# A change to a kernel

A Trainium2 kernel in raw Bass. Each change is traced through the code before it is run; then its result is given, and at the end why.

## The inputs

From the reference program:

~~~python
kernel_name = 'mk_xattn_ffn_d1_seqx_r8_f7d8eb'
~~~

The reference program's inputs, by name, type and shape:

~~~text
x: float32 [32, 56, 128]
ctx_1024: float32 [32, 1500, 128]
mask_BxSxS2_bf1: bool [32, 56, 1500]
L0_xattn_Wk: float32 [128, 128]
L0_xattn_bk: float32 [128]
L0_xattn_Wq: float32 [128, 128]
L0_xattn_bq: float32 [128]
L0_xattn_Wv: float32 [128, 128]
L0_xattn_bv: float32 [128]
L0_xattn_Wo: float32 [128, 128]
L0_xattn_bo: float32 [128]
L0_ffn_gate_w: float32 [128, 8]
L0_ffn_gate_b: float32 [8]
L0_ffn_w1: float32 [8, 128, 512]
L0_ffn_b1: float32 [8, 512]
L0_ffn_w2: float32 [8, 512, 128]
L0_ffn_b2: float32 [8, 128]
~~~

## The kernel

This version passes the check below. Parts that the changes do not touch are left out, as marked.

~~~python
from contextlib import ExitStack
import numpy as np
import concourse.bass as bass
from concourse import mybir
B, S, S2, D = 32, 56, 1500, 128
H, HD = 16, 8
E, FF, TOP_K = 8, 512, 2
CAP = int(1.25 * B * S / E)
SLOT_TILES, SLOT_TILE = 3, 96
SLOTS = SLOT_TILE * SLOT_TILES
PAD = 64
PAIRS = B // 2
GP = 2
GROUPS = PAIRS // GP
GT = GP * 2 * PAD
UNITS = 2 * PAIRS
KEYS = S + 1
HP = H // 2
# ... lines 19 to 35 stand in the diff
WQK = WQK_TOKEN + PAIRS
WVO_GATE, WVO_GB, WVO_BO = 2 * D, 2 * D + E, 2 * D + E + GP * E
WVO = WVO_BO + D
SCALE = float(1.0 / np.sqrt(np.float32(HD)))
def act_order():
    uses = [("k", 0), ("norm", 0), ("q", 0), ("norm", 1), ("qk", 1)]
# ... lines 42 to 54 left out
def wait(eng, sem, value):
    if value <= 0:
        return
    eng.wait_ge(sem, value)
def hold(eng, passed):
    eng.sem_inc(passed, 1)
def build(nc, x, ctx_t, ctx, mask, wqk, wvo, consts_b, w1, b1, w2, b2, out):
    f32, bf16, i32, u8 = mybir.dt.float32, mybir.dt.bfloat16, mybir.dt.int32, mybir.dt.uint8
    ALU, ACT, X = mybir.AluOpType, mybir.ActivationFunctionType, mybir.AxisListType.X
    add, sub, mult = ALU.add, ALU.subtract, ALU.mult
    with ExitStack() as stack:
        def sb(name, shape, dt=f32):
            return stack.enter_context(nc.sbuf_tensor(name, shape, dt))
        def sem(name):
            return stack.enter_context(nc.semaphore(name))
# ... lines 70 to 75 stand in the diff
        cb = sb("cb", [128, CB], bf16)
        ident_b, before, valid = cb[:, 0:128], cb[:, CB_BEFORE:CB_BEFORE + 128], cb[:, CB_VALID:CB_VALID + 128]
        causal, base_row, one_row_b = cb[:, CB_CAUSAL:CB_CAUSAL + S], cb[0:1, CB_BASE:CB_BASE + GP * E], cb[0:1, CB_ONE:CB]
        wqk_s = sb("wqk_s", [128, WQK])
        bk_s, bv_s = wqk_s[:, 2 * D + 1:2 * D + 2], wqk_s[:, 2 * D + 2:2 * D + 3]
        last_slot, head_of = wqk_s[:, WQK_LAST:WQK_LAST + E], wqk_s[:, WQK_HEAD:WQK_HEAD + HALF]
        expert_no, token = wqk_s[:, WQK_EXPERT:WQK_EXPERT + E], wqk_s[:, WQK_TOKEN:WQK]
        bqs = sb("bqs", [128, 1])
        minus_half, minus_one = sb("minus_half", [128, GP]), sb("minus_one", [128, GP])
        one_row = sb("one_row", [1, 128])
        wvo_s = sb("wvo_s", [128, WVO])
        bo_s = wvo_s[:, WVO_BO:WVO]
        b1_s = sb("b1_s", [128, E, FC])
        b2_s = sb("b2_s", [128, E, D])
        xs = sb("xs", [128, PAIRS, D])
        x2 = sb("x2", [128, PAIRS, D])
        ctxT = sb("ctxT", [128, B, 2, PAD])
        m8 = sb("m8", [128, PAIRS, S], u8)
        mc = sb("mc", [128, PAIRS, S], bf16)
        some = sb("some", [128, PAIRS], bf16)
        bias = sb("bias", [128, PAIRS, PAD], bf16)
        rows_kept = sb("rows_kept", [1, 1])
        all_gone = sb("all_gone", [1, 1], i32)
        key_sum = sb("key_sum", [128, D])
        keys_c = sb("keys_c", [128, KCH, D])
# ... lines 101 to 107 stand in the diff
        keys = [sb(f"keys{i}", [128, GT]) for i in range(2)]
        head_keys = [sb(f"head_keys{i}", [128, HALF, GT]) for i in range(2)]
        vals = [sb(f"vals{i}", [128, 2 * GP, HP, VW]) for i in range(2)]
        row_max = sb("row_max", [128, GP, H])
        probs = [sb(f"probs{p}", [128, H, PAD]) for p in range(GP)]
# ... lines 113 to 116 left out
        stat2, mv2 = sb("stat2", [128, GP, 6]), [sb(f"mv2_{i}", [128, GP, 2]) for i in range(2)]
        ve2, rs2 = sb("ve2", [128, GP]), sb("rs2", [128, GP])
        rec = [sb(f"rec{i}", [128, GP, REC]) for i in range(RECS)]
        xn2T = sb("xn2T", [128, GT])
        top = sb("top", [128, GP, E])
        top_i = sb("top_i", [128, GP, E], mybir.dt.uint32)
# ... lines 123 to 130 left out
        slot_i = [sb(f"slot_i{i}", [128, TOP_K, GP], i32) for i in range(2)]
        w1_s = sb("w1_s", [128, E, FF])
        w2_s = sb("w2_s", [128, E, FC, D])
        xg = sb("xg", [SLOT_TILE, E, SLOT_TILES, REC])
        xgT = [sb(f"xgT{i}", [128, SLOTS]) for i in range(2)]
        hid = [sb(f"hid{i}", [128, FC, SLOTS]) for i in range(2)]
# ... lines 137 to 174 stand in the diff
            return ring_b[RING[kind, t] % 2]
        def filled(kind, t):
            return RING[kind, t] + 1
        def post(kind, t):
            return post_b[POST[kind, t] % 2]
        def posted(kind, t):
            return POST[kind, t] + 1
        def tile_in(sems, t):
            return sems[min(t, 2)]
        def keys_copied(t):
            return 16 * H * len(range(2 if t % 2 == 0 else 1, t + 1, 2))
        def down(e, t):
# ... lines 187 to 192 stand in the diff
            sp.dma_start(ctxT[:, 0:2 * GP], ctx_t[:, 0:2 * GP]).then_inc(ctx_in[0], 16)
            sp.dma_start(xs[:, GP:2 * GP, :], x[:, GP:2 * GP, :]).then_inc(x_in[1], 16)
            sp.dma_start(ctxT[:, 2 * GP:4 * GP], ctx_t[:, 2 * GP:4 * GP]).then_inc(ctx_in[1], 16)
            sp.dma_start(xs[:, 2 * GP:, :], x[:, 2 * GP:, :]).then_inc(x_in[2], 16)
            sp.dma_start(ctxT[:, 4 * GP:], ctx_t[:, 4 * GP:]).then_inc(ctx_in[2], 16)
            def spread_keys(t):
                sp.wait_ge(ring_ev, filled("qk", t))
                wait(sp, score_d, GP * (t - 1))
                if t == 1:
                    sp.wait_ge(heads_clear, 1)
                for half in range(2):
                    for h in range(HALF):
                        rows = slice(PAD * half + HD * h, PAD * half + HD * (h + 1))
# ... lines 206 to 222 stand in the diff
            gp.memset(ident[:], 0.0).then_inc(const_step, 1)
            gp.memset(minus_half[:], -0.5).then_inc(const_step, 1)
            pool.wait_ge(const_step, 2)
            gp.affine_select(out=ident[:], in_=ident[:], compare_op=ALU.not_equal, fill=1.0, base=0,
                             pattern=[[-1, 128]], channel_multiplier=1).then_inc(ident_done, 1)
            gp.memset(minus_one[:], -1.0).then_inc(const_step, 1)
            gp.memset(mean[:], 0.0).then_inc(const_step, 1)
            gp.memset(earlier[:], 0.0).then_inc(earlier_d, 1)
            for i in range(2):
                gp.memset(vals[i][:], 0.0).then_inc(vals_clear, 1)
            def power1(t):
# ... lines 234 to 247 stand in the diff
                with pool.If(flag > 0):
                    gp.memset(key_sum[:], 0.0).then_inc(slow_step, 1)
                    quarters = ctx.rearrange("b (w c k) d -> (b w) c k d", w=KQ, k=KCH)
                    with pool.Fori(0, N_KCH) as c:
                        pool.wait_ge(slow_step, c * KCH + 1)
                        pool.dma_start(keys_c[:], quarters[:, c]).then_inc(slow_dma, 16)
                        pool.wait_ge(slow_dma, c * 16 + 16)
                        hold(pool, passed["pool"])
                        with pool.Fori(0, KCH) as k:
                            pool.wait_ge(slow_step, c * KCH + k + 1)
                            gp.tensor_tensor(key_sum[:], key_sum[:], keys_c[:, k, :], add).then_inc(slow_step, 1)
                    pool.wait_ge(slow_step, N_KCH * KCH + 1)
                    pool.dma_start(sums_d, key_sum[:]).then_inc(slow_dma, 16)
                    pool.wait_ge(slow_dma, 16 * N_KCH + 16)
                    pool.dma_start(quarter[:], sums_d.rearrange("(b w) d -> b w d", w=KQ)).then_inc(slow_dma, 16)
                    pool.wait_ge(slow_dma, 16 * N_KCH + 32)
                    for w in range(KQ):
                        gp.tensor_tensor(mean[:], mean[:], quarter[:, w, :], add).then_inc(slow_step, 1)
                        pool.wait_ge(slow_step, N_KCH * KCH + 2 + w)
# ... lines 267 to 279 stand in the diff
                wait(pool, xn2_d, GP * t)
                gp.tensor_tensor(rs2[:], ve2[:], minus_half[:], ALU.pow).then_inc(rs2_d, 1)
            def weigh(t):
                pool.wait_ge(onehot_d, t + 1)
                pool.wait_ge(ratio_d, t + 1)
                wait(pool, weigh_d, t)
                gp.tensor_scalar(den[:], ratio[:], 1.0, None, add).then_inc(weigh_step, 1)
                pool.wait_ge(weigh_step, 4 * t + 1)
                gp.tensor_tensor(weight[:, 0, :], den[:], minus_one[:], ALU.pow).then_inc(weigh_step, 1)
                pool.wait_ge(weigh_step, 4 * t + 2)
                gp.tensor_tensor(weight[:, 1, :], weight[:, 0, :], ratio[:], mult).then_inc(weigh_step, 1)
                pool.wait_ge(weigh_step, 4 * t + 3)
                gp.tensor_tensor(shares[:], onehot[:], weight[:].unsqueeze(3).broadcast_to([128, TOP_K, GP, E]), mult)\
                    .then_inc(weigh_step, 1)
                pool.wait_ge(weigh_step, 4 * t + 4)
                gp.tensor_tensor(rec[t % RECS][:, :, WEIGHT:WEIGHT + E], shares[:, 0], shares[:, 1], add).then_inc(weigh_d, 1)
            def count(t):
                pool.wait_ge(post_d, posted("rank", t))
                for p in range(GP):
                    pool.wait_ge(earlier_d, GP * t + p + 1)
# ... lines 300 to 305 stand in the diff
                hold(pool, passed["pool"])
                if t == 0:
                    pool.wait_ge(slots_cleared, 16)
                for p in range(GP):
                    for k in range(TOP_K):
                        gp.indirect_dma_start(
# ... lines 312 to 363 stand in the diff
        def _(act):
            sc = nc.scalar
            act.dma_start(wqk_s[:], wqk).then_inc(wqk_in, 16)
# ... lines 367 to 372 stand in the diff
                return sc.activation(queries[t % 2][:], ring(kind, t)[:, 0:GT], ACT.Identity, bias=bqs[:], scale=SCALE)
            def empty_keys(kind, t, first):
                act.wait_ge(ring_d, filled(kind, t))
                if t >= 3:
# ... lines 377 to 382 stand in the diff
            def empty_qk(t):
                empty_queries("qk", t)
                empty_keys("qk", t, GT).then_inc(ring_ev, 1)
            def empty_norm(t):
                act.wait_ge(ring_d, filled("norm", t))
                if t:
                    act.wait_ge(ring_d, filled("qk" if t > 1 else "q", t - 1))
                sc.activation(xnT[:], ring("norm", t)[:, 0:GT], ACT.Copy).then_inc(ring_ev, 1)
            def empty_v(t):
# ... lines 392 to 396 left out
                for j in range(2):
                    half = slice(PAD * j, PAD * (j + 1))
                    last = sc.activation(vals[t % 2][half, :, :, (HD + 1) * j:(HD + 1) * j + HD],
# ... lines 400 to 412 left out
            def exponential(u):
                if not 0 <= u < UNITS:
                    return
                act.wait_ge(sub_d, u + 1)
                heads = probs[u // 2 % GP][:, HALF * (u % 2):HALF * (u % 2 + 1), 0:KEYS]
                sc.activation(heads, heads, ACT.Exp).then_inc(exp_d, 1)
            def evacuate(u):
# ... lines 420 to 423 left out
                if n >= 2:
                    act.wait_ge(post_d, posted("mix", n - 2))
                sc.activation(probsT[n % GP][:, 4 * i:4 * i + 4, :].rearrange("a h q -> a (h q)"), probT_b[i][:],
                              ACT.Copy).then_inc(probT_ev, 1)
            def ratios(t):
                act.wait_ge(gap_d, t + 1)
                wait(act, weigh_d, t)
# ... lines 431 to 443 stand in the diff
                evacuate(4 * (g - 1) + 3)
                if 0 <= g + 2 < GROUPS:
                    empty_qk(g + 2)
                if 0 <= g - 2 < GROUPS:
                    empty_moe(g - 2)
                if 0 <= g + 3 < GROUPS:
                    empty_norm(g + 3)
                exponential(4 * g + 2)
                evacuate(4 * g)
                if 0 <= g - 1 < GROUPS:
                    empty_y(g - 1)
                if 0 <= g - 2 < GROUPS:
                    ratios(g - 2)
# ... lines 457 to 467 stand in the diff
                    act.dma_start(w1_s[:], w1v).then_inc(w1_in, 16)
                if g == 3:
                    act.dma_start(w2_s[:], w2v).then_inc(w2_in, 16)
            act.wait_ge(wb_in, 32)
            def expert(e, i):
                act.wait_ge(xgT_d, e + 1)
                sc.activation(xgT[i][:], bank[4 + i][:, 0:SLOTS], ACT.Copy).then_inc(xgT_ev, 1)
                for f in (0, 2):
                    act.wait_ge(up_d, FC * e + f + 1)
                    sc.activation(hid[i][:, f, :], bank[f][:, 0:SLOTS], ACT.Relu, bias=b1_s[:, e, f:f + 1])\
# ... lines 478 to 483 stand in the diff
            def stats(first, tiles, stat, mv, stat_d, mv_d, done):
                for p in range(GP):
                    ve.bn_stats(stat[:, p, :], tiles[:, first + p, :]).then_inc(stat_d, 1)
                dve.wait_ge(stat_d, done + GP)
                hold(dve, passed["dve"])
                for p in range(GP):
                    ve.bn_aggr(mv[:, p, :], stat[:, p, :]).then_inc(mv_d, 1)
# ... lines 491 to 533 stand in the diff
                n, i = u // 2, u % 2
                p = n % GP
                heads = score_b[i][:].rearrange("q (h k) -> q h k", k=PAD)[:, :, 0:KEYS]
                rows = row_max[:, p, HALF * i:HALF * (i + 1)]
                dve.wait_ge(score_d, n + 1)
                ve.reduce_max(rows, heads, X).then_inc(max_d, 1)
                wait(dve, probT_d, u - 3)
                dve.wait_ge(max_d, u + 1)
                ve.tensor_tensor(probs[p][:, HALF * i:HALF * (i + 1), 0:KEYS], heads,
                                 rows.unsqueeze(2).broadcast_to([128, HALF, KEYS]), sub).then_inc(sub_d, 1)
            def divide(n):
# ... lines 545 to 549 left out
                if t:
                    dve.wait_ge(ring_d, filled("y", t - 1))
                ve.tensor_tensor(y[:, p, :].rearrange("q (h d) -> q h d", d=HD), heads[:, :, 0:HD],
                                 rden[:, p, :].unsqueeze(2).broadcast_to([128, H, HD]), mult).then_inc(post_read, 1)
            def residual(t):
                dve.wait_ge(xbo_d, t + 1)
                dve.wait_ge(post_d, posted("wo", t))
# ... lines 557 to 567 stand in the diff
                hold(dve, passed["dve"])
                for p in range(GP):
                    ve.max(top[:, p, :], gates[:, E * p:E * (p + 1)]).then_inc(top_d, 1)
                dve.wait_ge(top_d, GP * (t + 1))
                hold(dve, passed["dve"])
                for p in range(GP):
                    last = ve.max_index(top_i[:, p, :], top[:, p, :], gates[:, E * p:E * (p + 1)])
                last.then_inc(post_read, 1)
# ... lines 576 to 581 stand in the diff
                                 .broadcast_to([128, TOP_K, GP, E]), ALU.is_equal).then_inc(onehot_d, 1)
                dve.wait_ge(onehot_d, t + 1)
                wait(dve, earlier_d, GP * t + 1)
                ve.tensor_tensor(taken[:], onehot[:, 0], onehot[:, 1], add).then_inc(taken_d, 1)
            def slots(t):
                dve.wait_ge(post_d, posted("rank", t))
# ... lines 588 to 598 left out
                with nc.allow_low_precision(reason="slots are whole numbers, summed in float32"):
                    ve.reduce_sum(slot_i[t % 2][:], slot_k[:], X).then_inc(slot_d, 1)
            def mean_column(batches, last):
                dve.wait_ge(post_d, posted("mean", 0))
                n = batches.stop - batches.start
                step = ve.tensor_copy(ctxT[:, batches, :, S], post("mean", 0)[:, batches].unsqueeze(2).broadcast_to([128, n, 2]))
                step.then_inc(meanT_ev, 1)
# ... lines 606 to 632 stand in the diff
                    statistics1(g + 3)
                if 0 <= g - 2 < GROUPS:
                    divide(GP * (g - 2) + 1)
                if 0 <= g - 3 < GROUPS:
                    choose(g - 3)
            def expert(e, i):
                for f in (1, 3):
                    dve.wait_ge(up_d, FC * e + f + 1)
# ... lines 641 to 648 stand in the diff
                    .then_inc(b2w_d, 1)
                dve.wait_ge(b2w_d, e + 1)
                for t in range(SLOT_TILES):
                    dve.wait_ge(down_d, SLOT_TILES * e + (t + 1 if e == E - 1 else SLOT_TILES))
                    ve.scalar_tensor_tensor(ow[i][:, t, :], down(e, t), xg[:, e, t, WEIGHT + e:WEIGHT + e + 1], b2w[:, t, :],
                                            mult, add).then_inc(ow_d, 1)
# ... lines 655 to 660 stand in the diff
            def take_ring(kind, t):
                wait(pe, ring_ev, RING[kind, t] - 1)
                return ring(kind, t)
            def take_post(kind, t):
                wait(pe, post_read, POST[kind, t] - 1)
                return post(kind, t)
            def transposes(to, tiles):
                for p in range(GP):
                    last = tr(to[:, 128 * p:128 * (p + 1)], tiles[:, p, 0:D], ident[:])
# ... lines 670 to 673 left out
            def norm(t):
# ... lines 675 to 687 left out
            def values(t):
# ... lines 689 to 692 left out
                for b in range(2 * GP):
                    last = mm(to[:, D * b:D * (b + 1)], ctxT[:, 2 * GP * t + b].rearrange("c j k -> c (j k)"),
# ... lines 695 to 702 left out
            def scores_begin(n):
# ... lines 704 to 708 left out
                if n == GP:
                    pe.wait_ge(bias_late, 1)
                    pe.wait_ge(bias_gone, 1)
                lay_bias(n, 0)
            def scores(n):
                if not 0 <= n < PAIRS:
                    return
                t = n // GP
                if t == 0:
                    pe.wait_ge(ring_ev, filled("q", 0))
                    pe.wait_ge(first_keys_d, n + 1)
                elif n % GP == 0:
                    pe.wait_ge(ring_ev, filled("qk", t))
                    pe.wait_ge(head_keys_in[t % 2], keys_copied(t))
                lay_bias(n, 1)
                for j in range(2):
                    first = 128 * (n % GP) + PAD * j
                    for i in range(2):
                        lanes = slice(HALF * HD * i, HALF * HD * (i + 1))
                        last = mm(score_heads(i)[PAD * j:PAD * (j + 1)], queries[t % 2][lanes, first:first + PAD],
# ... lines 729 to 731 left out
            def transpose_probs(u):
# ... lines 733 to 739 left out
                for h in range(4):
                    hp = 4 * i + h
                    last = tr(probT_b[i][:, 128 * h:128 * (h + 1)],
                              probs[p][:, 2 * hp:2 * hp + 2, :].rearrange("q h k -> q (h k)"), ident[:])
                last.then_inc(probT_d, 1)
            def mix(n):
# ... lines 746 to 751 left out
                for hp in range(HP):
                    for j in range(2):
                        last = mm(to[PAD * j:PAD * (j + 1), VW * hp:VW * (hp + 1)],
# ... lines 755 to 763 left out
            def output(t):
                pe.wait_ge(ring_ev, filled("y", t))
                to = take_post("wo", t)
                for p in range(GP):
                    last = mm(to[:, 128 * p:128 * (p + 1)], yT[:, 128 * p:128 * (p + 1)], wvo_s[:, D:2 * D],
                              start=True, stop=True)
                last.then_inc(post_d, 1)
            def gate(t):
# ... lines 772 to 775 left out
                for p in range(GP):
                    last = mm(to[:, E * p:E * (p + 1)], xn2T[:, 128 * p:128 * (p + 1)],
# ... lines 778 to 833 left out
            def transpose_slots(e, i):
                pe.wait_ge(xg_in[e], 16)
                wait(pe, xgT_ev, e - 1)
                for t in range(SLOT_TILES):
                    last = tr(bank[4 + i][:, SLOT_TILE * t:SLOT_TILE * (t + 1)], xg[:, e, t, 0:D],
                              ident[0:SLOT_TILE, 0:SLOT_TILE])
                last.then_inc(xgT_d, 1)
            def expert(e, i):
# ... lines 842 to 854 left out
                if e < E - 1:
                    for f in range(FC):
                        pe.wait_ge(hid_v if f % 2 else hid_a, 2 * e + 1 + f // 2)
                        for t in range(SLOT_TILES):
                            last = mm(down(e, t), hid[i][:, f, SLOT_TILE * t:SLOT_TILE * (t + 1)], w2_s[:, e, f, :],
# ... lines 860 to 919 left out
~~~

## The check

Each version is built for the chip and then run in the instruction-level simulator with its race detector on. The run must end, and the outputs must be finite and agree with the reference within bounds. A version can fail by a data race, a semaphore race, a deadlock, NaN or inf, wrong values, a read of memory that it has not written, or a refusal by the build. The simulator fills memory that was never written with NaN and refuses most reads of bytes that still belong to an earlier tile.

## Change 1, to the kernel above

~~~diff
--- before.py
+++ after.py
@@ -19,17 +19,17 @@
 HALF = H // 2
 VW = 2 * (HD + 1)
 FC = FF // 128
-WEIGHT, TOKEN = D, D + E
-REC = D + E + 1
+WEIGHT, TOKEN, LOWER = D, D + E, D + E + 1
+REC = D + E + 2
 RECS = 3
-N_OUT = PAIRS * 128
+N_DST = TOP_K * PAIRS * 128
 FAR = 8192.0
 GONE = -1.0e30
-OUT_CHUNKS = [(0, 4), (4, 6), (6, GROUPS)]
+CHUNKS = [(n, 4) for n in range(0, PAIRS, 4)]
 KQ = 4
 KCH = 25
 N_KCH = S2 // KQ // KCH
-WARM_START, WARM_SLOTS = 14, 20
+WARM_START, WARM_SLOTS = 11, 20
 CB_BEFORE, CB_VALID, CB_CAUSAL, CB_BASE, CB_ONE = 128, 256, 384, 384 + S, 384 + S + GP * E
 CB = CB_ONE + 128
 WQK_LAST, WQK_HEAD, WQK_EXPERT, WQK_TOKEN = 2 * D + 3, 2 * D + 3 + E, 2 * D + 3 + E + HALF, 2 * D + 3 + 2 * E + HALF
@@ -70,6 +70,7 @@
         def dram(name, shape, dt=f32):
             return nc.dram_tensor(name, shape, dt, kind="Internal").ap()
         slots_d = dram("slots_d", (E * SLOTS, REC))
+        choice_d = dram("choice_d", (N_DST, D))
         sums_d = dram("sums_d", (KQ * B, D))
         ident = sb("ident", [128, 128])
         warm = sb("warm", [128, 512], bf16)
@@ -101,7 +102,7 @@
         quarter = sb("quarter", [B, KQ, D])
         mean = sb("mean", [B, D])
         stat1, mv1 = sb("stat1", [128, GP, 6]), [sb(f"mv1_{i}", [128, GP, 2]) for i in range(2)]
-        ve1, rs1 = sb("ve1", [128, GP]), sb("rs1", [128, GP])
+        ve1, rs1, nb1 = (sb(n, [128, GP]) for n in ("ve1", "rs1", "nb1"))
         xn = sb("xn", [128, GP, D])
         xnT = sb("xnT", [128, GT])
         queries = [sb(f"queries{i}", [128, GT]) for i in range(2)]
@@ -137,38 +138,47 @@
         b2w = sb("b2w", [SLOT_TILE, SLOT_TILES, D])
         ow = [sb(f"ow{i}", [SLOT_TILE, SLOT_TILES, D]) for i in range(2)]
         dst_i = [sb(f"dst_i{i}", [SLOT_TILE, SLOT_TILES], i32) for i in range(2)]
+        upper = sb("upper", [SLOT_TILE, SLOT_TILES])
         zeros = sb("zeros", [128, E * SLOTS // 128, REC])
+        chosen = sb("chosen", [128, TOP_K, PAIRS, D])
         bank = [stack.enter_context(nc.psum_tensor(f"bank{i}", [128, 512], f32)) for i in range(8)]
         score_b, probT_b, ring_b, post_b = bank[0:2], bank[2:4], bank[4:6], bank[6:8]
         x_in = [sem(f"x_in{i}") for i in range(3)]
         ctx_in = [sem(f"ctx_in{i}") for i in range(3)]
         wqk_in, mask_in, wvo_in, wb_in, consts_in = (sem(n) for n in ("wqk_in", "mask_in", "wvo_in", "wb_in", "consts_in"))
         mean_done, meanT_ev, slow_dma, slow_step = (sem(n) for n in ("mean_done", "meanT_ev", "slow_dma", "slow_step"))
-        slots_cleared, zeros_done, empties_done = (sem(n) for n in ("slots_cleared", "zeros_done", "empties_done"))
-        passed = {n: sem(f"passed_{n}") for n in ("dve", "pool")}
+        slots_cleared, choices_cleared, zeros_done, empties_done = (
+            sem(n) for n in ("slots_cleared", "choices_cleared", "zeros_done", "empties_done"))
+        passed = {n: sem(f"passed_{n}") for n in ("dve", "pool", "act")}
         const_step, warm_done, one_done, bias_step, bias_done, bias_late, bias_gone, probs_clear, vals_clear = (
             sem(n) for n in ("const_step", "warm_done", "one_done", "bias_step", "bias_done", "bias_late", "bias_gone",
                              "probs_clear", "vals_clear"))
+        table_in = sem("table_in")
         ident_done, keys_clear, heads_clear = sem("ident_done"), sem("keys_clear"), sem("heads_clear")
         flag_step, flag_done, bqs_done = (sem(n) for n in ("flag_step", "flag_done", "bqs_done"))
-        stat1_d, mv1_d, ve1_d, rs1_d, xn_d, xbo_d = (sem(n) for n in ("stat1_d", "mv1_d", "ve1_d", "rs1_d", "xn_d", "xbo_d"))
+        stat1_d, mv1_d, ve1_d, rs1_d, nb1_d, xn_d, xbo_d = (
+            sem(n) for n in ("stat1_d", "mv1_d", "ve1_d", "rs1_d", "nb1_d", "xn_d", "xbo_d"))
         ring_d, ring_ev, post_d, post_read = (sem(n) for n in ("ring_d", "ring_ev", "post_d", "post_read"))
         first_keys_d = sem("first_keys_d")
         head_keys_in = [sem(f"head_keys_in{i}") for i in range(2)]
         score_d, max_d, sub_d, exp_d = (sem(n) for n in ("score_d", "max_d", "sub_d", "exp_d"))
         probT_d, probT_ev, rden_d, y_d = (sem(n) for n in ("probT_d", "probT_ev", "rden_d", "y_d"))
         stat2_d, mv2_d, ve2_d, rs2_d, xn2_d = (sem(n) for n in ("stat2_d", "mv2_d", "ve2_d", "rs2_d", "xn2_d"))
-        top_d, onehot_d, gap_d, ratio_d, weigh_step, weigh_d, taken_d, earlier_d, place, slot_d, token_d = (
+        top_d, onehot_d, gap_d, ratio_d, weigh_step, weigh_d, taken_d, earlier_d, place, slot_d, token_d, lower_d = (
             sem(n) for n in ("top_d", "onehot_d", "gap_d", "ratio_d", "weigh_step", "weigh_d", "taken_d", "earlier_d", "place",
-                             "slot_d", "token_d"))
+                             "slot_d", "token_d", "lower_d"))
         disp_out = [sem(f"disp_out{i}") for i in range(RECS)]
-        w1_in, w2_in, x2_out = sem("w1_in"), sem("w2_in"), sem("x2_out")
+        w1_in, w2_in = sem("w1_in"), sem("w2_in")
         xg_in = [sem(f"xg_in{e}") for e in range(E)]
         xgT_d, xgT_ev, up_d, hid_a, hid_v = (sem(n) for n in ("xgT_d", "xgT_ev", "up_d", "hid_a", "hid_v"))
-        down_d, b2w_d, dst_d, ow_d, comb_out = (sem(n) for n in ("down_d", "b2w_d", "dst_d", "ow_d", "comb_out"))
+        down_d, b2w_d, upper_d, dst_d, ow_d = (sem(n) for n in ("down_d", "b2w_d", "upper_d", "dst_d", "ow_d"))
+        comb_out = [sem(f"comb_out{i}") for i in range(2)]
+        lower_in = sem("lower_in")
+        upper_in = [sem(f"upper_in{c}") for c in range(len(CHUNKS))]
+        lower_add, out_d, out_out = (sem(n) for n in ("lower_add", "out_d", "out_out"))
         block = stack.enter_context(nc.Block())
         slots_v = slots_d.rearrange("(e t p) r -> e p t r", t=SLOT_TILES, p=SLOT_TILE)
-        out_rows = out.rearrange("p n d -> (p n) d")
+        choice_v = choice_d.rearrange("(k p n) d -> p k n d", k=TOP_K, p=128)
         w1v = w1.rearrange("e d f -> d e f")
         w2v = w2.rearrange("e (f p) d -> p e f d", p=128)
         def ring(kind, t):
@@ -187,6 +197,13 @@
             if e == E - 1:
                 return bank[(4, 5, 7)[t]][0:SLOT_TILE, 0:D]
             return bank[6 + e % 2][0:SLOT_TILE, D * t:D * (t + 1)]
+        def load_upper(eng, c):
+            n, size = CHUNKS[c]
+            eng.dma_start(chosen[:, 1, n:n + size], choice_v[:, 1, n:n + size]).then_inc(upper_in[c], 16)
+        def store(eng, c):
+            n, size = CHUNKS[c]
+            eng.wait_ge(out_d, c + 1)
+            eng.dma_start(out[:, n:n + size, :], x2[:, n:n + size, :]).then_inc(out_out, 16)
         @block.sync
         def _(sp):
             sp.dma_start(xs[:, 0:GP, :], x[:, 0:GP, :]).then_inc(x_in[0], 16)
@@ -206,17 +223,22 @@
                         sp.dma_start(head_keys[t % 2][rows, h, :], keys[t % 2][rows, :]).then_inc(head_keys_in[t % 2], 16)
             for t in range(1, GROUPS):
                 spread_keys(t)
-            for first, last in OUT_CHUNKS:
-                sp.wait_ge(post_read, posted("wo", last - 1))
-                sp.dma_start(out[:, GP * first:GP * last, :], x2[:, GP * first:GP * last, :]).then_inc(x2_out, 16)
             for i in range(RECS):
                 uses = len(range(i, GROUPS, RECS))
                 sp.wait_ge(disp_out[i], 16 * TOP_K * GP * uses)
             for e in range(E):
                 sp.dma_start(xg[:, e], slots_v[e]).then_inc(xg_in[e], 16)
-            sp.wait_ge(x2_out, 16 * len(OUT_CHUNKS))
+            sp.wait_ge(comb_out[0], 16 * SLOT_TILES * 4)
+            sp.wait_ge(comb_out[1], 16 * SLOT_TILES * 3)
+            sp.dma_start(chosen[:, 0], choice_v[:, 0]).then_inc(lower_in, 16)
+            sp.wait_ge(comb_out[1], 16 * SLOT_TILES * 4)
+            for c in (0, 2):
+                load_upper(sp, c)
+            for c in (0, 2):
+                store(sp, c)
+            sp.wait_ge(out_out, 16 * len(CHUNKS))
             sp.wait_ge(slots_cleared, 16)
-            sp.wait_ge(comb_out, 16 * SLOT_TILES * E)
+            sp.wait_ge(choices_cleared, 16 * TOP_K)
         @block.gpsimd
         def _(pool):
             gp = nc.gpsimd
@@ -234,14 +256,6 @@
                 pool.wait_ge(ve1_d, t + 1)
                 wait(pool, xn_d, GP * t)
                 gp.tensor_tensor(rs1[:], ve1[:], minus_half[:], ALU.pow).then_inc(rs1_d, 1)
-            def normalise(t):
-                pool.wait_ge(rs1_d, t + 1)
-                if t:
-                    pool.wait_ge(ring_d, filled("norm", t - 1))
-                hold(pool, passed["pool"])
-                for p in range(GP):
-                    gp.tensor_scalar(xn[:, p, :], xs[:, GP * t + p, :], mv1[t % 2][:, p, 0:1], rs1[:, p:p + 1], sub, mult)\
-                        .then_inc(xn_d, 1)
             def means():
                 pool.wait_ge(flag_done, 1)
                 flag = pool.value_load(all_gone[0:1, 0:1], min_val=0, max_val=1)
@@ -267,13 +281,8 @@
                     gp.tensor_scalar(mean[:], mean[:], 1.0 / S2, None, mult).then_inc(slow_step, 1)
                     pool.wait_ge(slow_step, N_KCH * KCH + 2 + KQ)
                 pool.sem_inc(mean_done, 1)
-            def records(t):
-                pool.wait_ge(rs2_d, t + 1)
+            def add_tokens(t):
                 wait(pool, disp_out[t % RECS], 16 * TOP_K * GP * (t // RECS))
-                hold(pool, passed["pool"])
-                for p in range(GP):
-                    gp.tensor_scalar(rec[t % RECS][:, p, 0:D], x2[:, GP * t + p, :], mv2[t % 2][:, p, 0:1], rs2[:, p:p + 1],
-                                     sub, mult).then_inc(xn2_d, 1)
                 gp.tensor_copy(rec[t % RECS][:, :, TOKEN], token[:, GP * t:GP * (t + 1)]).then_inc(token_d, 1)
             def power2(t):
                 pool.wait_ge(ve2_d, t + 1)
@@ -300,6 +309,7 @@
                     gp.tensor_tensor(earlier[:], earlier[:], taken[:, p, :], add).then_inc(earlier_d, 1)
             def scatter(t):
                 pool.wait_ge(xn2_d, GP * (t + 1))
+                pool.wait_ge(lower_d, t + 1)
                 pool.wait_ge(token_d, t + 1)
                 pool.wait_ge(weigh_d, t + 1)
                 pool.wait_ge(slot_d, t + 1)
@@ -312,52 +322,47 @@
                             out=slots_d, out_offset=bass.IndirectOffsetOnAxis(ap=slot_i[t % 2][:, k, p:p + 1], axis=0),
                             in_=rec[t % RECS][:, p, :], in_offset=None, bounds_check=E * SLOTS - 1,
                             oob_is_err=False).then_inc(disp_out[t % RECS], 16)
+            def add_bo(t):
+                gp.tensor_tensor(x2[:, GP * t:GP * (t + 1), :], xs[:, GP * t:GP * (t + 1), :],
+                                 bo_s.unsqueeze(1).broadcast_to([128, GP, D]), add).then_inc(xbo_d, 1)
+            gp.memset(head_keys[1][:], 0.0).then_inc(heads_clear, 1)
             power1(0)
-            normalise(0)
-            pool.wait_ge(wqk_in, 16)
-            pool.wait_ge(ring_ev, filled("k", 0))
-            gp.tensor_tensor(head_keys[0][:, :, 128:GT], keys[0][:, 128:GT].unsqueeze(1).broadcast_to([128, HALF, 128]),
-                             head_of.unsqueeze(2).broadcast_to([128, HALF, 128]), mult).then_inc(first_keys_d, 1)
             power1(1)
-            gp.memset(head_keys[1][:], 0.0).then_inc(heads_clear, 1)
-            for g in range(-1, GROUPS + 4):
-                if 0 <= g - 3 < GROUPS:
-                    records(g - 3)
-                if 0 <= g + 2 < GROUPS:
-                    normalise(g + 2)
-                if g == -1:
-                    means()
+            gp.memset(chosen[:, 0], 0.0).then_inc(empties_done, 1)
+            means()
+            power1(2)
+            gp.memset(zeros[:], 0.0).then_inc(zeros_done, 1)
+            pool.wait_ge(zeros_done, 1)
+            gp.memset(zeros[:, :, TOKEN], FAR).then_inc(empties_done, 1)
+            pool.wait_ge(wvo_in, 16)
+            for i in range(3):
+                pool.wait_ge(x_in[i], 16)
+            for g in range(GROUPS + 4):
                 if 0 <= g - 4 < GROUPS:
                     scatter(g - 4)
                 if 0 <= g - 3 < GROUPS:
-                    weigh(g - 3)
+                    power2(g - 3)
+                    add_tokens(g - 3)
                 if 0 <= g + 3 < GROUPS:
                     power1(g + 3)
+                if 0 <= g - 3 < GROUPS:
+                    weigh(g - 3)
                 if 0 <= g - 3 < GROUPS - 1:
                     count(g - 3)
-                if 0 <= g - 2 < GROUPS:
-                    power2(g - 2)
-                if g == -1:
-                    gp.memset(zeros[:], 0.0).then_inc(zeros_done, 1)
-                    pool.wait_ge(zeros_done, 1)
-                    gp.memset(zeros[:, :, TOKEN], FAR).then_inc(empties_done, 1)
-                    pool.wait_ge(wvo_in, 16)
-                if 0 <= g < GROUPS:
-                    pool.wait_ge(tile_in(x_in, g), 16)
-                    gp.tensor_tensor(x2[:, GP * g:GP * (g + 1), :], xs[:, GP * g:GP * (g + 1), :],
-                                     bo_s.unsqueeze(1).broadcast_to([128, GP, D]), add).then_inc(xbo_d, 1)
+                if g < 3:
+                    for t in range(3 * g, min(3 * g + 3, GROUPS)):
+                        add_bo(t)
             def send(e, i):
                 if e == 0:
-                    pool.wait_ge(x2_out, 16 * len(OUT_CHUNKS))
-                wait(pool, comb_out, 16 * SLOT_TILES * e)
+                    pool.wait_ge(choices_cleared, 16 * TOP_K)
                 pool.wait_ge(dst_d, e + 1)
                 for t in range(SLOT_TILES):
                     pool.wait_ge(ow_d, SLOT_TILES * e + t + 1)
                     hold(pool, passed["pool"])
                     gp.indirect_dma_start(
-                        out=out_rows, out_offset=bass.IndirectOffsetOnAxis(ap=dst_i[i][:, t:t + 1], axis=0),
-                        in_=ow[i][:, t, :], in_offset=None, bounds_check=N_OUT - 1, oob_is_err=False,
-                        compute_op=add).then_inc(comb_out, 16)
+                        out=choice_d, out_offset=bass.IndirectOffsetOnAxis(ap=dst_i[i][:, t:t + 1], axis=0),
+                        in_=ow[i][:, t, :], in_offset=None, bounds_check=N_DST - 1,
+                        oob_is_err=False).then_inc(comb_out[i], 16)
             for e in range(E):
                 send(e, e % 2)
         @block.scalar
@@ -367,6 +372,15 @@
             act.dma_start(m8[:], mask).then_inc(mask_in, 16)
             act.dma_start(cb[:], consts_b).then_inc(consts_in, 16)
             act.dma_start(wvo_s[:], wvo).then_inc(wvo_in, 16)
+            act.wait_ge(one_done, 1)
+            sc.activation(rows_kept[:], one_row[0:1, 0:1], ACT.Exp).then_inc(table_in, 1)
+            def normalise(t):
+                act.wait_ge(nb1_d, t + 1)
+                if t:
+                    act.wait_ge(ring_d, filled("norm", t - 1))
+                for p in range(GP):
+                    sc.activation(xn[:, p, :], xs[:, GP * t + p, :], ACT.Identity, bias=nb1[:, p:p + 1],
+                                  scale=rs1[:, p:p + 1]).then_inc(xn_d, 1)
             def empty_queries(kind, t):
                 act.wait_ge(ring_d, filled(kind, t))
                 wait(act, score_d, GP * (t - 1))
@@ -377,6 +391,7 @@
                     act.wait_ge(head_keys_in[t % 2], keys_copied(t - 2))
                 if t == 2:
                     act.wait_ge(first_keys_d, 2)
+                    hold(act, passed["act"])
                 return sc.activation(keys[t % 2][:].rearrange("p (b k) -> p b k", k=PAD)[:, :, 0:S],
                                      ring(kind, t)[:, first:first + 2 * GP * S].rearrange("p (b k) -> p b k", k=S),
                                      ACT.Identity, bias=bk_s)
@@ -431,13 +446,21 @@
                 sc.activation(ratio[:], gap[:], ACT.Exp).then_inc(ratio_d, 1)
             act.wait_ge(keys_clear, 2)
             act.wait_ge(wqk_in, 16)
+            normalise(0)
             empty_keys("k", 0, 0).then_inc(ring_ev, 1)
             empty_norm(0)
             act.wait_ge(bqs_done, 1)
             empty_queries("q", 0).then_inc(ring_ev, 1)
+            act.wait_ge(ring_ev, filled("k", 0))
+            for h in range(HALF):
+                last = sc.activation(head_keys[0][:, h, 128:GT], keys[0][:, 128:GT], ACT.Copy, scale=head_of[:, h:h + 1])
+            last.then_inc(first_keys_d, 1)
+            normalise(1)
+            empty_norm(1)
             act.wait_ge(bias_step, 3)
             sc.activation(bias[:, GP:, 0:S], mc[:, GP:, :], ACT.Copy, bias=GONE, scale=-GONE).then_inc(bias_late, 1)
-            empty_norm(1)
+            exponential(0)
+            normalise(2)
             for g in range(-1, GROUPS + 2):
                 if 0 <= g < GROUPS:
                     empty_v(g)
@@ -457,11 +480,16 @@
                 evacuate(4 * g + 1)
                 exponential(4 * g + 3)
                 evacuate(4 * g + 2)
-                exponential(4 * g + 4)
+                if g >= 0:
+                    exponential(4 * g + 4)
                 exponential(4 * g + 5)
+                if 0 <= g + 4 < GROUPS:
+                    normalise(g + 4)
                 if g == 0:
-                    act.wait_ge(empties_done, 1)
+                    act.wait_ge(empties_done, 2)
                     act.dma_start(slots_d.rearrange("(p a) r -> p a r", p=128), zeros[:]).then_inc(slots_cleared, 16)
+                    for k in range(TOP_K):
+                        act.dma_start(choice_v[:, k], chosen[:, 0]).then_inc(choices_cleared, 16)
                     act.dma_start(b1_s[:], b1).then_inc(wb_in, 16)
                 if g == 1:
                     act.dma_start(b2_s[:], b2.partition_broadcast(128).rearrange("p (e d) -> p e d", e=E)).then_inc(wb_in, 16)
@@ -478,6 +506,11 @@
                         .then_inc(hid_a, 1)
             for e in range(E):
                 expert(e, e % 2)
+            act.wait_ge(comb_out[1], 16 * SLOT_TILES * 4)
+            for c in (1, 3):
+                load_upper(act, c)
+            for c in (1, 3):
+                store(act, c)
         @block.vector
         def _(dve):
             ve = nc.vector
@@ -491,43 +524,20 @@
                 dve.wait_ge(mv_d, done + GP)
             def statistics1(t):
                 dve.wait_ge(tile_in(x_in, t), 16)
-                wait(dve, xn_d, GP * (t - 1))
                 hold(dve, passed["dve"])
                 stats(GP * t, xs, stat1, mv1[t % 2], stat1_d, mv1_d, GP * t)
                 wait(dve, rs1_d, t)
                 ve.tensor_scalar(ve1[:], mv1[t % 2][:, :, 1], 1e-5, None, add).then_inc(ve1_d, 1)
+            def shift1(t):
+                dve.wait_ge(rs1_d, t + 1)
+                wait(dve, xn_d, GP * t)
+                ve.scalar_tensor_tensor(nb1[:], mv1[t % 2][:, :, 0], -1.0, rs1[:], mult, mult).then_inc(nb1_d, 1)
             def keep(tiles, step):
                 n = tiles.stop - tiles.start
                 ve.tensor_tensor(mc[:, tiles, :], m8[:, tiles, :], causal.unsqueeze(1).broadcast_to([128, n, S]), mult)\
                     .then_inc(bias_step, 1)
                 dve.wait_ge(bias_step, step + 1)
                 ve.reduce_max(some[:, tiles], mc[:, tiles, :], X).then_inc(bias_step, 1)
-            ve.memset(warm[:], 1.0).then_inc(warm_done, 1)
-            for i in range(2):
-                ve.memset(keys[i][:], 0.0).then_inc(keys_clear, 1)
-            ve.memset(one_row[:], 1.0).then_inc(one_done, 1)
-            for p in range(GP):
-                ve.memset(probs[p][:, :, KEYS:PAD], 0.0).then_inc(probs_clear, 1)
-            statistics1(0)
-            dve.wait_ge(wqk_in, 16)
-            ve.tensor_scalar(bqs[:], wqk_s[:, 2 * D:2 * D + 1], SCALE, None, mult).then_inc(bqs_done, 1)
-            dve.wait_ge(ring_ev, filled("k", 0))
-            ve.tensor_tensor(head_keys[0][:, :, 0:128], keys[0][:, 0:128].unsqueeze(1).broadcast_to([128, HALF, 128]),
-                             head_of.unsqueeze(2).broadcast_to([128, HALF, 128]), mult).then_inc(first_keys_d, 1)
-            dve.wait_ge(mask_in, 16)
-            dve.wait_ge(consts_in, 16)
-            keep(slice(0, GP), 0)
-            ve.tensor_scalar(bias[:, 0:GP, 0:S], mc[:, 0:GP, :], -1.0, -GONE, add, mult).then_inc(bias_done, 1)
-            dve.wait_ge(bias_step, 2)
-            ve.tensor_scalar(bias[:, 0:GP, S], some[:, 0:GP], GONE, None, mult).then_inc(bias_done, 1)
-            keep(slice(GP, PAIRS), 2)
-            dve.wait_ge(bias_step, 4)
-            ve.tensor_scalar(bias[:, GP:, S], some[:, GP:], GONE, None, mult).then_inc(bias_gone, 1)
-            statistics1(1)
-            dve.wait_ge(post_d, posted("kept", 0))
-            ve.reduce_sum(rows_kept[:], post("kept", 0)[0:1, 0:PAIRS], X).then_inc(post_read, 1)
-            dve.wait_ge(post_read, posted("kept", 0))
-            ve.tensor_scalar(all_gone[:], rows_kept[:], B * S - 0.5, None, ALU.is_lt).then_inc(flag_done, 1)
             def softmax(u):
                 if not 0 <= u < UNITS:
                     return
@@ -557,11 +567,17 @@
                 tiles = x2[:, GP * t:GP * (t + 1), :].rearrange("q p d -> q (p d)")
                 ve.tensor_tensor(tiles, tiles, post("wo", t)[:, 0:GT], add).then_inc(post_read, 1)
                 dve.wait_ge(post_read, posted("wo", t))
-                wait(dve, xn2_d, GP * (t - 1))
                 hold(dve, passed["dve"])
                 stats(GP * t, x2, stat2, mv2[t % 2], stat2_d, mv2_d, GP * t)
                 wait(dve, rs2_d, t)
                 ve.tensor_scalar(ve2[:], mv2[t % 2][:, :, 1], 1e-5, None, add).then_inc(ve2_d, 1)
+            def records(t):
+                dve.wait_ge(rs2_d, t + 1)
+                wait(dve, disp_out[t % RECS], 16 * TOP_K * GP * (t // RECS))
+                hold(dve, passed["dve"])
+                for p in range(GP):
+                    ve.tensor_scalar(rec[t % RECS][:, p, 0:D], x2[:, GP * t + p, :], mv2[t % 2][:, p, 0:1], rs2[:, p:p + 1],
+                                     sub, mult).then_inc(xn2_d, 1)
             def choose(t):
                 gates = post("gate", t)
                 dve.wait_ge(post_d, posted("gate", t))
@@ -576,6 +592,7 @@
                 wait(dve, ratio_d, t)
                 ve.tensor_tensor(gap[:], top[:, :, 1], top[:, :, 0], sub).then_inc(gap_d, 1)
                 dve.wait_ge(post_read, posted("gate", t))
+                ve.tensor_tensor(rec[t % RECS][:, :, LOWER], top_i[:, :, 0], top_i[:, :, 1], ALU.min).then_inc(lower_d, 1)
                 wait(dve, weigh_d, t)
                 ve.tensor_tensor(onehot[:], expert_no.unsqueeze(1).unsqueeze(1).broadcast_to([128, TOP_K, GP, E]),
                                  top_i[:, :, 0:TOP_K].rearrange("q p k -> q k p").unsqueeze(3)
@@ -606,27 +623,65 @@
                 if last:
                     dve.wait_ge(meanT_ev, 2)
                     dve.sem_inc(post_read, 1)
-            for g in range(-1, GROUPS + 4):
+            ve.memset(warm[:], 1.0).then_inc(warm_done, 1)
+            ve.memset(one_row[:], 1.0).then_inc(one_done, 1)
+            for i in range(2):
+                ve.memset(keys[i][:], 0.0).then_inc(keys_clear, 1)
+            for p in range(GP):
+                ve.memset(probs[p][:, :, KEYS:PAD], 0.0).then_inc(probs_clear, 1)
+            dve.wait_ge(vals_clear, 2)
+            for i in range(2):
+                ve.memset(vals[i][0:PAD, :, :, HD], 1.0)
+                last = ve.memset(vals[i][PAD:128, :, :, VW - 1], 1.0)
+            last.then_inc(vals_clear, 1)
+            statistics1(0)
+            dve.wait_ge(wqk_in, 16)
+            ve.tensor_scalar(bqs[:], wqk_s[:, 2 * D:2 * D + 1], SCALE, None, mult).then_inc(bqs_done, 1)
+            shift1(0)
+            dve.wait_ge(mask_in, 16)
+            dve.wait_ge(consts_in, 16)
+            keep(slice(0, GP), 0)
+            ve.tensor_scalar(bias[:, 0:GP, 0:S], mc[:, 0:GP, :], -1.0, -GONE, add, mult).then_inc(bias_done, 1)
+            dve.wait_ge(bias_step, 2)
+            ve.tensor_scalar(bias[:, 0:GP, S], some[:, 0:GP], GONE, None, mult).then_inc(bias_done, 1)
+            dve.wait_ge(ring_ev, filled("k", 0))
+            ve.tensor_tensor(head_keys[0][:, :, 0:128], keys[0][:, 0:128].unsqueeze(1).broadcast_to([128, HALF, 128]),
+                             head_of.unsqueeze(2).broadcast_to([128, HALF, 128]), mult).then_inc(first_keys_d, 1)
+            statistics1(1)
+            keep(slice(GP, PAIRS), 2)
+            dve.wait_ge(bias_step, 4)
+            ve.tensor_scalar(bias[:, GP:, S], some[:, GP:], GONE, None, mult).then_inc(bias_gone, 1)
+            shift1(1)
+            softmax(0)
+            dve.wait_ge(post_d, posted("kept", 0))
+            ve.reduce_sum(rows_kept[:], post("kept", 0)[0:1, 0:PAIRS], X).then_inc(post_read, 1)
+            dve.wait_ge(post_read, posted("kept", 0))
+            ve.tensor_scalar(all_gone[:], rows_kept[:], B * S - 0.5, None, ALU.is_lt).then_inc(flag_done, 1)
+            softmax(1)
+            statistics1(2)
+            shift1(2)
+            dve.wait_ge(ctx_in[0], 16)
+            dve.wait_ge(ctx_in[1], 16)
+            mean_column(slice(0, 4 * GP), False)
+            statistics1(3)
+            softmax(2)
+            softmax(3)
+            shift1(3)
+            dve.wait_ge(ctx_in[2], 16)
+            mean_column(slice(4 * GP, B), True)
+            for g in range(2, GROUPS + 4):
                 softmax(4 * (g - 1))
                 softmax(4 * (g - 1) + 1)
-                if g == -1:
-                    dve.wait_ge(vals_clear, 2)
-                    for i in range(2):
-                        ve.memset(vals[i][0:PAD, :, :, HD], 1.0)
-                        last = ve.memset(vals[i][PAD:128, :, :, VW - 1], 1.0)
-                    last.then_inc(vals_clear, 1)
-                    dve.wait_ge(ctx_in[0], 16)
-                    dve.wait_ge(ctx_in[1], 16)
-                    mean_column(slice(0, 4 * GP), False)
-                if g == 1:
-                    dve.wait_ge(ctx_in[2], 16)
-                    mean_column(slice(4 * GP, B), True)
                 if 0 <= g - 3 < GROUPS:
                     residual(g - 3)
+                if 0 <= g + 2 < GROUPS:
+                    shift1(g + 2)
                 if 0 <= g - 4 < GROUPS:
                     slots(g - 4)
                 softmax(4 * (g - 1) + 2)
                 softmax(4 * (g - 1) + 3)
+                if 0 <= g - 3 < GROUPS:
+                    records(g - 3)
                 if 0 <= g - 2 < GROUPS:
                     divide(GP * (g - 2))
                 if 0 <= g + 3 < GROUPS:
@@ -641,8 +696,11 @@
                     ve.tensor_scalar(hid[i][:, f, :], bank[f][:, 0:SLOTS], b1_s[:, e, f:f + 1], 0.0, add, ALU.max)\
                         .then_inc(hid_v, 1)
                 dve.wait_ge(xg_in[e], 16)
-                wait(dve, comb_out, 16 * SLOT_TILES * (e - 1))
-                ve.tensor_copy(dst_i[i][:], xg[:, e, :, TOKEN]).then_inc(dst_d, 1)
+                wait(dve, comb_out[i], 16 * SLOT_TILES * (e // 2))
+                ve.tensor_scalar(upper[:], xg[:, e, :, LOWER], e - 0.5, float(PAIRS * 128), ALU.is_lt, mult)\
+                    .then_inc(upper_d, 1)
+                dve.wait_ge(upper_d, e + 1)
+                ve.tensor_tensor(dst_i[i][:], upper[:], xg[:, e, :, TOKEN], add).then_inc(dst_d, 1)
                 wait(dve, ow_d, SLOT_TILES * e)
                 ve.tensor_tensor(b2w[:], b2_s[0:SLOT_TILE, e, :].unsqueeze(1).broadcast_to([SLOT_TILE, SLOT_TILES, D]),
                                  xg[:, e, :, WEIGHT + e].unsqueeze(2).broadcast_to([SLOT_TILE, SLOT_TILES, D]), mult)\
@@ -655,6 +713,15 @@
             dve.wait_ge(wb_in, 32)
             for e in range(E):
                 expert(e, e % 2)
+            dve.wait_ge(lower_in, 16)
+            for c, (n, size) in enumerate(CHUNKS):
+                tiles = x2[:, n:n + size, :]
+                ve.tensor_tensor(tiles, tiles, chosen[:, 0, n:n + size, :], add).then_inc(lower_add, 1)
+            for c, (n, size) in enumerate(CHUNKS):
+                dve.wait_ge(upper_in[c], 16)
+                dve.wait_ge(lower_add, c + 1)
+                tiles = x2[:, n:n + size, :]
+                ve.tensor_tensor(tiles, tiles, chosen[:, 1, n:n + size, :], add).then_inc(out_d, 1)
         @block.tensor
         def _(pe):
             mm, tr = nc.tensor.matmul, nc.tensor.transpose
~~~

### Trace

1. The hunks in order.
- Constants: `LOWER`, REC 137 to 138, `N_DST`, `CHUNKS` (four chunks of 4 pairs), `WARM_START`.
- DRAM `choice_d`; SBUF `nb1`, `upper`, `chosen`.
- Semaphores: `nb1_d`, `lower_d`, `upper_d`, `table_in`, `choices_cleared`, split `comb_out`, `lower_in`, `upper_in`, `lower_add`, `out_d`, `out_out`.
- SP: early stores of `out` go; loads of `chosen` and the final stores come.
- Pool: `normalise`, `records` and half of the first head keys leave; `add_tokens` and `add_bo` come; the prologue and loop start change from g=-1 to g=0; sends become plain scatters to `choice_d`.
- ACT: a table-warming Exp into `rows_kept`, `normalise`, half of the first head keys, clears of `choice_d`, chunk loads and stores.
- DVE: `shift1` and `records` come; the prologue is rewritten; the loop starts at g=2 instead of g=-1; experts compute `dst_i` from LOWER; final adds.

2. Space. Large tiles per partition: `w1_s` 16 KiB, `w2_s` 16, `ctxT` 16, `head_keys` 16, `chosen` 16, `xg` about 13, `keys_c` 12.5, `zeros` about 10, `hid` 9, `xs` and `x2` 16 together, `probs` and its transposes about 16. With the smaller tiles this comes to roughly 200 KiB, not every declaration being printed. The Trainium skill's SBUF page gives about 208 KiB usable. No overflow is shown.

3. Does the Exp into `rows_kept` collide with the DVE reduction? ACT writes it before `empty_keys("k", 0, 0).then_inc(ring_ev, 1)`. DVE executes `dve.wait_ge(ring_ev, filled("k", 0))` before `ve.reduce_sum(rows_kept[:], ...)`. ACT is strict FIFO, so the later ACT increment follows the Exp. Its input `one_row` is covered by `act.wait_ge(one_done, 1)`. Closed.

4. Can `first_keys_d` be met by the wrong increment? PE waits `first_keys_d, n + 1`; DVE increments for columns 0:128 and ACT for 128:256. Nothing directly orders the two. DVE needs only `ring_ev` for k 0 and the mask work; ACT first passes `empty_norm(0)` and `empty_queries("q", 0)`, each waiting on PE, and then eight activations. DVE is expected first, but this is a schedule argument, not an ordering. It remains a possible fault.

5. Rotation of `nb1`, `rs1` and `xn`. `shift1(t)` waits `xn_d, GP * t`, so `normalise(t-1)` has read `nb1`. `power1(t)` waits the same, and `normalise(t-1)` itself waited for `nb1_d >= t`, so DVE's read of `rs1` is covered too. `normalise(t)` waits for the transposes of t-1 in `ring_d`. Closed as protection; the counts need a run.

6. Running the statistics chain. GROUPS = 16 // 2 = 8. In the new DVE prologue the calls are, in order: `statistics1(0)`, `shift1(0)`, `statistics1(1)`, `shift1(1)`, `statistics1(2)`, `shift1(2)`, `statistics1(3)`, `shift1(3)`. Each `statistics1` ends in one `.then_inc(ve1_d, 1)`, so `ve1_d` is 4 when the loop starts.

7. The loop is `for g in range(2, GROUPS + 4)`. First trip g=2: `softmax(4)`, `softmax(5)`, no residual since g-3 = -1, then `shift1(g + 2)` = `shift1(4)`. That runs `dve.wait_ge(rs1_d, t + 1)`, a wait for 5. The loop's own `statistics1(g + 3)` sits at the end of the trip and is `statistics1(5)`. Who runs `statistics1(4)`? In the old loop, starting at -1, g=-1 gave 2, g=0 gave 3, g=1 gave 4 and g=2 gave 5. The new prologue replaces trips -1, 0 and 1 but contains only 2 and 3. The hunk prints the whole stretch from the first memset to the loop, and index 4 is not there.

8. Can Pool still bring `rs1_d` to 5? Pool runs `power1(0)`, `power1(1)`, `power1(2)`, then `power1(3)` in its g=0 trip and `power1(4)` in g=1. `power1(t)` has `pool.wait_ge(ve1_d, t + 1)`, so `power1(4)` waits for `ve1_d >= 5`. The only increment of `ve1_d` is in `statistics1`, on DVE. With four calls made, `rs1_d` stops at 4. DVE waits on Pool for `rs1_d` 5, and Pool waits on DVE for `ve1_d` 5. The cycle holds on every schedule. DVE is in order, so `statistics1(5)` behind the wait cannot be reached.

9. Does an earlier wait hang or fail before that? Pool `power1(1)` needs `ve1_d` 2 and `xn_d` 2: DVE reaches `statistics1(1)` and ACT `normalise(0)`. `means()` needs `flag_done`, raised before `softmax(1)`. `power1(2)` needs `xn_d` 4 from `normalise(1)` and `ve1_d` 3. `shift1(3)` needs `rs1_d` 4 from `power1(3)`, which needs `ve1_d` 4 and `xn_d` 6 from `normalise(2)`. ACT calls that after `exponential(0)`, whose `sub_d` comes from `softmax(0)`. The startup can get to g=2, subject to PE lines left out.

10. The later parts, briefly. The DVE write of LOWER follows `records(t)`, which waited for the scatter of t-3. `dst_i[i]` at expert e waits `comb_out[i]` for `e // 2` earlier sends, 48 per send, matching three scatters of 16. SP waits for four sends on parity 0, and first three then four on parity 1. The lower choice is at most expert 6, so seven experts cover it. These counts agree, and execution does not reach them.

11. Weighing. The unordered pair in `first_keys_d` is possible but timing favours the intended order. The missing `statistics1(4)` is certain: DVE stops in `shift1(4)` and Pool in `power1(4)`, after which ACT, PE and SP starve. The forecast is a deadlock in the third group of the software pipeline.

Verdict before the run: it deadlocks (chance of passing: 3 in 100).

### Result

The version failed with a semaphore race.

~~~text
SemaphoreRace: PE (I-2131) waits for semaphore $149 first_keys_d >= 1, which can be met by DVE (I-1251) (incremented it to 1) and also by Activation (I-802) (incremented it to 2): on hardware the wait may pass after either.
~~~

## Trying a fix

Step 4 found the race: PE's `first_keys_d >= 1` ($149, I-2131) is met by DVE I-1251 or Activation I-802. ACT must increment after DVE; one wait keeps the shared counts. The missing `statistics1(4)` from steps 7 and 8 would deadlock next, so the prologue regains it.

~~~diff
--- before.py
+++ after.py
@@ -453,4 +453,5 @@
             empty_queries("q", 0).then_inc(ring_ev, 1)
             act.wait_ge(ring_ev, filled("k", 0))
+            act.wait_ge(first_keys_d, 1)
             for h in range(HALF):
                 last = sc.activation(head_keys[0][:, h, 128:GT], keys[0][:, 128:GT], ACT.Copy, scale=head_of[:, h:h + 1])
@@ -670,4 +671,5 @@
             dve.wait_ge(ctx_in[2], 16)
             mean_column(slice(4 * GP, B), True)
+            statistics1(4)
             for g in range(2, GROUPS + 4):
                 softmax(4 * (g - 1))
~~~

ACT's increment now follows DVE's, so count 1 means columns 0:128 and count 2 means both halves. DVE's half needs only earlier ACT work, so the wait adds no cycle. `statistics1(4)` needs `rs1_d` 4, which `shift1(3)` already awaited, and it lets `power1(4)` feed `shift1(4)`. No space or semaphore is added. The risk is another fault behind these two, likely in the order of left-out PE work. Chance of passing: 66 in 100.

The patched version passed the check.

The pass confirms the two edits together; neither was tested alone, and the patched version was not run on a chip. The patch cures the race but over-orders: ACT's half now starts after DVE's, although only ACT's increment had to come after DVE's. "ACT must increment after DVE" is too strong: a second semaphore would do. "DVE's half needs only earlier ACT work" is false: it also waits for Pool through `vals_clear` and `rs1_d`, and for loads. None of these stands behind ACT's half, so the added wait still closes no cycle.

## Why change 1 failed

An increment that a wait for at least a count did not count is safe when it is ordered after the wait, or after the increments that the wait counted. For pair n = 0, ACT's increment in the failing version was ordered after neither, so DVE and ACT could each satisfy PE's wait. The wait for 2 at n = 1 needs both increments and is sound. The rule is the checker's rule for semaphores, and its message applies it here.

The second fault has its own rule: a count that one engine waits for has to be reachable from increments that do not stand behind that wait. With `statistics1(4)` missing, they did.

A chip could be harmed by the race. If ACT finished first, PE would start pair 0 on columns DVE had not written (likely, since the operand slice is left out). The engines run unsynchronised, as the Trainium skill's architecture page states.

In the earlier passing kernel Pool and DVE shared `first_keys_d`. No printed line ordered them there either, so what protected that version is unclear.

The trace in hindsight. Step 4 went wrong. It quoted `first_keys_d, n + 1`, saw that nothing orders DVE and ACT, and then let "DVE is expected first" reduce the fault to a possible one. Expected timing is no order. Its sentence that DVE needs only `ring_ev` for k 0 and the mask work was also false: DVE first passes `vals_clear`, `statistics1(0)`, the wait for `wqk_in`, and `shift1(0)` with its wait for `rs1_d`. The printed wait for 1, with two unordered increments of 1 on different engines, was reason to forecast a semaphore race.

Step 11 ranked the deadlock first because it is certain on every schedule. It did not compare where each fault is met: PE waits on `first_keys_d` for its first scores, before DVE's loop trip g = 2, and the checker objects there to the missing order itself.

The deadlock of steps 7 and 8 holds by the code: four `ve1_d` increments against a wait for 5. No run showed it, because the race ended the first run and the patched version adds `statistics1(4)` together with the cure for the race.

To carry over. When a change moves or reorders producers on different engines that share a counting semaphore, check each wait below the full count. If an increment that the wait does not count is ordered neither after the wait nor after the increments that it counts, and could satisfy the wait in their place, treat it as a semaphore race whatever the expected timing, and rank it by where its wait is met.
